# A change to a kernel

A Trainium2 kernel in raw Bass. Each change is traced through the code before it is run; then its result is given, and at the end why.

## The inputs

From the reference program:

~~~python
kernel_name = 'mk_decoder_preln_d2_seqx_r8_1da5e3'
~~~

The reference program's inputs, by name, type and shape:

~~~text
x: float32 [32, 64, 256]
ctx_2048: float32 [32, 64, 256]
L0_attn_wq_codes: float32 [256, 2048]
L0_attn_wq_scales: float32 [8, 2048]
L0_attn_bq: float32 [2048]
L0_attn_wk_codes: float32 [256, 2048]
L0_attn_wk_scales: float32 [8, 2048]
L0_attn_bk: float32 [2048]
L0_attn_wv_codes: float32 [256, 2048]
L0_attn_wv_scales: float32 [8, 2048]
L0_attn_bv: float32 [2048]
L0_attn_wo_codes: float32 [2048, 256]
L0_attn_wo_scales: float32 [64, 256]
L0_attn_bo: float32 [256]
L0_xattn_wq: float32 [256, 2048]
L0_xattn_wk: float32 [256, 512]
L0_xattn_wv: float32 [256, 512]
L0_xattn_wo: float32 [2048, 256]
L0_xattn_wk_ctx: float32 [256, 512]
L0_xattn_wv_ctx: float32 [256, 512]
L0_xattn_q_norm_w: float32 [128]
L0_xattn_k_norm_w: float32 [128]
L0_ffn_w_gate: float32 [256, 1024]
L0_ffn_w_up: float32 [256, 1024]
L0_ffn_w_down: float32 [1024, 256]
L1_attn_Wq: float32 [256, 256]
L1_attn_Wk: float32 [256, 64]
L1_attn_Wv: float32 [256, 64]
L1_attn_Wo: float32 [256, 256]
L1_ffn_gate_weight: float32 [32, 256]
L1_ffn_gate_up_proj: float32 [32, 192, 256]
L1_ffn_down_proj: float32 [32, 256, 96]
L1_ffn_similarity: float32 [32, 32]
~~~

## The kernel

This version passes the check below. Parts that the changes do not touch are left out, as marked.

~~~python
import numpy as np
from contextlib import ExitStack, contextmanager
import concourse.bass as bass
from concourse import mybir
F32 = mybir.dt.float32
F16 = mybir.dt.float16
I32 = mybir.dt.int32
BF16 = mybir.dt.bfloat16
ALU = mybir.AluOpType
ACT = mybir.ActivationFunctionType
AX = mybir.AxisListType
P = 128
B, S, D = 32, 64, 256
TOKENS = B * S
KD = D // P
TILES = TOKENS // P
SUBS = 4
STEPS = TILES // SUBS
TOK = SUBS * P
LN_EPS = 1e-5
class Tally:
    def __init__(self, core, name, per):
        self.sem = core.sem(name)
        self.per = per
    def at(self, i, k):
        return i * self.per + (self.per + k)
    def before(self, i, k):
        return i * self.per + k
# ... lines 29 to 55 left out
        self.ps = ctx.enter_context(nc.psum_tensor("ps", [P, 8, 512], F32))
# ... lines 57 to 59 left out
        self.ident = base.take([P, P], F32)
        self.headmask = base.take([P, 8], F32)
        self.stats = base.take([P, TILES, 6], F32)
        self.meanvar = base.take([P, TILES, 2], F32)
        self.rstd = base.take([P, TILES, 1], F32)
# ... lines 65 to 67 left out
        self.own = self.sem("split_hi")
        self.passed = self.sem("passed")
    def sem(self, name):
        handle = self.nc.alloc_semaphore(name)
        self.sems.append(handle)
        return handle
    @contextmanager
    def stage(self):
        kept, self.sems = self.sems, []
# ... lines 77 to 81 left out
    step = min(CHUNK, src.shape[1])
    return [(src[:, c:c + step], *(p[:, c:c + step] for p in parts)) for c in range(0, src.shape[1], step)]
def stage_weights(core, sp, jobs, first):
    for j, (src, hi, lo) in enumerate(jobs, first):
# ... lines 86 to 88 left out
def split_weights(core, pool, jobs, first, own):
    nc = core.nc
    for j, (src, hi, lo) in enumerate(jobs, first):
        raw = core.staging[0:src.shape[0], j % 2, 0:src.shape[1]]
        pool.wait_ge(core.s_staged[j % 2], 16 * (j // 2 + 1))
        nc.gpsimd.tensor_copy(hi, raw).then_inc(own, 1)
        pool.wait_ge(own, j + 1)
        nc.gpsimd.tensor_tensor(lo, raw, hi, ALU.subtract).then_inc(core.s_split, 1)
        pool.wait_ge(core.s_split, j + 1)
# ... lines 98 to 110 left out
    for _ in range(3):
        step(nc.vector.scalar_tensor_tensor(out=t, in0=out, scalar=-0.5, in1=v, op0=ALU.mult, op1=ALU.mult))
        step(nc.vector.tensor_tensor(u, t, out, ALU.mult))
        step(nc.vector.scalar_tensor_tensor(out=out, in0=u, scalar=1.5, in1=out, op0=ALU.add, op1=ALU.mult))
def measure(core, dve, tile):
    dve.sem_inc(core.passed, 1)
    core.nc.vector.bn_stats(core.stats[:, tile, :], core.x[:, tile, :])
# ... lines 118 to 123 left out
def normalise(core, dve, out, tile):
    return core.nc.vector.tensor_scalar(out, core.x[:, tile, :], core.meanvar[:, tile, 0:1], core.rstd[:, tile, :],
                                        ALU.subtract, ALU.mult)
def spread(ap, n):
    return ap.unsqueeze(len(ap.shape)).broadcast_to([*ap.shape, n])
def steps(engine, body):
    body(0, lambda k: k >= 0)
    with engine.Fori(1, STEPS) as i:
        body(i, lambda k: True)
    body(STEPS, lambda k: k < 0)
def credit(eng, *tallies):
    for t in tallies:
        eng.sem_inc(t.sem, t.per)
def product(nc, out, stationary, moving, start, stop, group=True):
    pairs = [(a, b) for x, a in enumerate(stationary) for y, b in enumerate(moving) if x + y < 2]
    for n, (a, b) in enumerate(pairs):
        last = nc.tensor.matmul(out, a, b, start=start and n == 0, stop=stop and n == len(pairs) - 1,
                                skip_group_check=not group)
    return last
# ... lines 143 to 167 left out
def attn_stage(core, w, jobs=(), first=0):
    nc, ps = core.nc, core.ps
    Q, K, V, SC, T, O, A = 0, 1, 2, 3, 4, 5, (6, 7)
    region = Region(core, AT_ATTN)
    sb = lambda shape, dt=F32: region.take(shape, dt)
    bias, bo = sb([P, 3, ATTN_HEADS]), sb([P, D])
    x_all = [sb([P, STEPS, KD, TOK], F16) for p in range(2)]
    xT = [sb([P, KD, TOK], F16) for p in range(2)]
    xnorm = sb([P, ATTN_RING, D])
# ... lines 177 to 182 left out
    pT = sb([P, 2, TOK])
    oT = [sb([P, 2, TOK], F16) for p in range(2)]
    scores = ps[:, SC, :].rearrange("p (b s k) -> p b s k", b=2, k=S)
    sem = lambda name: core.sem("attn_" + name)
# ... lines 187 to 190 left out
    s_normed, s_turned, s_hi, s_lo, s_biased = (sem(c) for c in ("normed", "x_turned", "x_hi", "x_lo", "biased"))
    tally = lambda name, per: Tally(core, "attn_" + name, per)
# ... lines 193 to 200 left out
    turned = tally("probs_turned", ATTN_HEADS)
# ... lines 202 to 206 left out
    added = tally("added", SUBS)
# ... lines 208 to 311 left out
            def body(i, alive):
                for t in range(ATTN_HEADS):
                    h = t - 1
                    if alive(h):
                        act.wait_ge(shifted.sem, shifted.at(i, h + 1))
                        act.wait_ge(probs.sem, probs.at(i, 2 * h - 2))
                        nc.scalar.activation(e[:, h % 2], shift[:, h % 2], ACT.Exp, scale=ATTN_SCALE).then_inc(exped.sem, 1)
                    h = t - 3
                    if alive(h):
                        act.wait_ge(turned.sem, turned.at(i, h + 1))
                        act.wait_ge(mixed.sem, mixed.at(i, h - 1))
                        nc.scalar.activation(pT[:, h % 2, :], ps[:, T, :], ACT.Copy).then_inc(pT_kept.sem, 1)
                    if alive(t):
                        h, g, s = t, t // ATTN_GROUP, t % ATTN_GROUP
                        act.wait_ge(q_ready.sem, q_ready.at(i, h + 1))
                        act.wait_ge(scored.sem, scored.at(i, h - 1))
                        nc.scalar.activation(qT[:, h % 2, :], ps[:, Q, :], ACT.Identity, bias=bias[:, 0, h:h + 1]).then_inc(q_kept.sem, 1)
                        act.wait_ge(v_ready.sem, v_ready.at(i, t + 1))
                        act.wait_ge(mixed.sem, mixed.at(i, (g - 1) * ATTN_GROUP))
                        nc.scalar.activation(v[:, g % 2, s, :], ps[:, V, :], ACT.Copy).then_inc(v_kept.sem, 1)
                    h = t - 3
                    if alive(h):
                        hh = h % ATTN_HEADS
                        act.wait_ge(mixed.sem, mixed.at(i, h + 1))
                        act.wait_ge(projected.sem, projected.at(i, h - 1))
                        nc.scalar.activation(oT[0][:, h % 2, :], ps[:, O, :], ACT.Identity, bias=bias[:, 2, hh:hh + 1]).then_inc(o_hi.sem, 1)
# ... lines 338 to 451 left out
CROSS_REP = CROSS_HEADS // CROSS_KVH
# ... lines 453 to 456 left out
CROSS_TURNS = 2 + CROSS_KVH
# ... lines 458 to 462 left out
        self.kv = [region.take([P, 4, KD, CROSS_KVH * CROSS_HD], F16) for p in range(2)]
# ... lines 464 to 474 left out
def cross_stage(core, w, jobs=(), first=0):
    nc, ps = core.nc, core.ps
    QP, KVP, TQ, SC, PT, O, ACC, LNB = range(8)
    tally = lambda name, per: Tally(core, "x_" + name, per)
    xn = tally("xn", SUBS)
    xn_turned = tally("xn_turned", SUBS)
    x_hi = tally("x_hi", SUBS)
    x_lo = tally("x_lo", SUBS)
# ... lines 483 to 491 left out
    turned, turn_kept = tally("turned", SUBS * CROSS_TURNS), tally("turn_kept", SUBS * CROSS_TURNS)
# ... lines 493 to 499 left out
    added = tally("added", SUBS)
# ... lines 501 to 504 left out
    with ExitStack() as own:
        def sb(name, shape, dt):
            return region.take(shape, dt)
        xT = [sb(f"xT{p}", [P, 2, KD, P], F16) for p in range(2)]
        cT = [sb(f"cT{p}", [P, 2, KD, P], F16) for p in range(2)]
        xnorm = sb("xnorm", [P, 2, D], F32)
# ... lines 511 to 523 left out
        pT = sb("pT", [P, 2, 2, CROSS_REP * S], F32)
# ... lines 525 to 529 left out
        ident = sb("ident", [P, P], BF16)
# ... lines 531 to 688 left out
        def _(dve):
# ... lines 690 to 702 left out
            def body(i, alive):
# ... lines 704 to 774 left out
        def _(pool):
# ... lines 776 to 781 left out
            for i in range(STEPS + 1):
                alive = (lambda k: k >= 0) if i == 0 else (lambda k: k < 0) if i == STEPS else (lambda k: True)
                for t in range(CROSS_UNITS):
# ... lines 785 to 805 left out
                    if alive(k) and g == 0:
# ... lines 807 to 813 left out
                        nc.gpsimd.tensor_tensor(cT[1][:, s % 2], src, cT[0][:, s % 2], ALU.subtract).then_inc(c_lo.sem, 1)
                        if tile + 2 < TILES:
                            pool.wait_ge(c_lo.sem, c_lo.at(i, s + 1))
                            load_context(tile + 2)
                    if i < STEPS:
                        a, b = (len(jobs) * (i * CROSS_UNITS + t + c) // (STEPS * CROSS_UNITS) for c in (0, 1))
# ... lines 820 to 827 stand in the diff
        self.up = [region.take([P, KD, FFN_FF], F16) for p in range(2)]
        self.down = [region.take([P, FFN_FFT, D], F16) for p in range(2)]
    def jobs(self, core):
# ... lines 831 to 833 left out
                out += chunks(core.ins[name][k * P:(k + 1) * P, :], [q[:, k, :] for q in w])
        for t in range(FFN_FFT):
            out += chunks(core.ins["L0_ffn_w_down"][t * P:(t + 1) * P, :], [q[:, t, :] for q in self.down])
# ... lines 837 to 1021 stand in the diff
class ChannelKeys:
    def __init__(self, core):
        self.rows = Region(core, AT_CHANNEL_K).take([P, CH_RING, CH_SETS, D], F16)
        self.split = core.nc.dram_tensor("ch_keys", (TILES, CH_HEADS, CH_KEYROWS, D), F16, kind="Internal").ap()
    def store(self, sp, tile, hi, lo, sem):
# ... lines 1027 to 1033 left out
def channel_stage(core, keys):
    nc, ps = core.nc, core.ps
    A, T, O = (0, 2), (4, 5, 6), 7
    kp = keys.rows
    region = Region(core, (AT_CHANNEL_K[1], AT_CHANNEL[1]))
    sb = lambda shape, dt=F32: region.take(shape, dt)
    qp = sb([P, CH_RING, CH_SETS, D], F16)
    xnorm = sb([P, D])
    xs = sb([P, 2, 2, D], F16)
    vraw = sb([P, 2, KD, P])
    vz = sb([P, 2, KD, CH_RGS, CH_HALF, 32])
    m = sb([P, 2, CH_RGS, CH_HALF, KD])
    mT = sb([32, 2, P], F16)
    pT = sb([P, 3, CH_RGS, KD, D])
    osb = sb([P, 2, D])
    oo, inv = sb([P, 2, D]), sb([P, 2, D])
    total, part = sb([P, 2, CH_HEADS * D // P]), sb([P, 2, CH_HEADS * D // P])
    od = nc.dram_tensor("ch_out", (TILES, CH_RGS, 2, 32, D), F32, kind="Internal").ap()
    rd = nc.dram_tensor("ch_inverse", (TILES, CH_HEADS, D), F32, kind="Internal").ap()
# ... lines 1053 to 1059 stand in the diff
    def a_first(t):
        return 2 * t + turns(t)
    def a_turn(half):
        t = (half + 1) * CH_HALF
        return 2 * t + turns(t) + (1 if t < CH_SLOTS else 0)
    def a_second(t):
        return 2 * t + turns(t) + 1 + (1 if t > 0 and t % CH_HALF == 0 else 0)
    def bank(user):
        return A[user % 2]
    with nc.Block() as block:
        @block.sync
        def _(sp):
            cols = core.ins["ctxT"].rearrange("(k p) n -> p k n", p=P)
            def load_q(tile, parts):
                sp.wait_ge(s_lo, tile + 1)
                if tile >= CH_RING:
                    sp.wait_ge(s_scoredT, 2 * CH_SETS * (tile - CH_RING + 1))
                for n in parts:
                    p, ch = n // CH_CH, n % CH_CH
                    sp.dma_start(qp[n:P:32, tile % CH_RING], xs[ch:P:CH_CH, tile % 2, p % 2]).then_inc(q_in[tile % 2], 16)
            def load_v(tile):
                if tile >= 2:
                    sp.wait_ge(s_vset, 2 * CH_HALF * (tile - 1))
# ... lines 1083 to 1089 stand in the diff
                sp.dma_start(od[half // 2, :, half % 2], osb[:, half % 2]).then_inc(o_out[half % 2], 16)
            def load_total(tile):
                for n in range(2):
# ... lines 1093 to 1095 left out
                sp.dma_start(total[:, tile % 2], od[tile, :, :, 16:16 + CH_HALF, :].rearrange("c g j (q d) -> (c g) (j q) d", q=CH_CH)).then_inc(t_in[tile % 2], 16)
# ... lines 1097 to 1099 left out
            def load_out(tile):
                sp.wait_ge(i_out[tile % 2], 16 * (tile // 2 + 1))
                if tile >= 2:
                    sp.wait_ge(s_finished, tile - 1)
# ... lines 1104 to 1109 stand in the diff
            for n in range(TILES + 3):
                if 0 <= 2 * n - 1 < CH_HALVES:
                    load_max(2 * n - 1)
                if 0 <= 2 * n - 3 < CH_HALVES:
                    store_out(2 * n - 3)
                if CH_KEYS_AHEAD <= n + 2 < TILES:
                    sp.wait_ge(s_scoredT, 2 * CH_SETS * max(0, n + 2 - CH_RING + 1))
# ... lines 1117 to 1129 left out
                if n + 2 < TILES:
                    load_q(n + 2, range(9, CH_KEYROWS))
                    load_v(n + 2)
                if 0 <= n - 2 < TILES:
# ... lines 1134 to 1201 stand in the diff
                        if g == 0 and b >= 3:
                            act.wait_ge(s_mixed, b - 2)
# ... lines 1204 to 1211 stand in the diff
                        nc.scalar.activation(osb[:, half % 2], ps[:, O, 0:D], ACT.Copy).then_inc(s_okept, 1)
        @block.vector
        def _(dve):
            settle(core, dve, "ch")
            dve.drain().then_inc(s_ones, 1)
            def top(user, t, half_pair):
                dve.wait_ge(s_scored, user + 1)
# ... lines 1219 to 1229 left out
            for t in range(CH_SLOTS + 1):
                if t < CH_SLOTS:
                    top(a_first(t), t, 0)
                if t % CH_HALF == 0 and t > 0:
                    half = t // CH_HALF - 1
                    user = a_turn(half)
# ... lines 1236 to 1246 left out
            measured(TILES - 3)
            for tile in range(TILES - 2, TILES):
                invert(tile)
# ... lines 1250 to 1255 stand in the diff
                if tile >= 2:
                    pool.wait_ge(q_in[tile % 2], 16 * CH_KEYROWS * (tile // 2))
                if tile >= 1:
                    pool.wait_ge(s_lo, tile)
                nc.gpsimd.tensor_scalar(xnorm, core.x[:, tile, :], core.meanvar[:, tile, 0:1], core.rstd[:, tile, :],
                                        ALU.subtract, ALU.mult).then_inc(s_norm, 1)
                pool.wait_ge(s_norm, tile + 1)
                nc.gpsimd.tensor_copy(xs[:, tile % 2, 0], xnorm).then_inc(s_hi, 1)
                pool.wait_ge(s_hi, tile + 1)
                nc.gpsimd.tensor_tensor(xs[:, tile % 2, 1], xnorm, xs[:, tile % 2, 0], ALU.subtract).then_inc(s_lo, 1)
# ... lines 1266 to 1298 left out
class AlibiWeights:
# ... lines 1300 to 1304 left out
    def jobs(self, core):
# ... lines 1306 to 1310 left out
def alibi_stage(core, w, keys):
    nc, ps = core.nc, core.ps
    LNB, QB, KB_, VB, SC, PT, O, ACC = range(8)
    tally = lambda name, per: Tally(core, "al_" + name, per)
    normed, x_lo = tally("normed", SUBS), tally("x_lo", SUBS)
    xn_turned, x_hi = tally("xn_turned", SUBS), tally("x_hi", SUBS)
# ... lines 1317 to 1323 left out
    projected, added = tally("projected", SUBS), tally("added", SUBS)
    s_const, s_zero = core.sem("al_const"), core.sem("al_zero")
    c_in = [core.sem("al_c_in0"), core.sem("al_c_in1")]
    c_out = [core.sem("al_c_out0"), core.sem("al_c_out1")]
    c_hi, c_lo, s_ones, k_in = (core.sem("al_" + c) for c in ("c_hi", "c_lo", "c_ones", "k_in"))
    L_TURN, L_PROJ, L_SCORE, L_PROB, L_PTURN, L_MIX, L_OUT = 1, 2, 4, 5, 7, 7, 8
    region = Region(core, AT_FFN)
    sb = lambda name, shape, dt: region.take(shape, dt)
    xT = [sb(f"xT{p}", [P, 2, KD, P], F16) for p in range(2)]
    xnorm = sb("xnorm", [P, 2, D], F32)
# ... lines 1334 to 1339 left out
    pT = sb("pT", [P, 2, 4, P], F32)
# ... lines 1341 to 1346 left out
    with nc.Block() as block:
        @block.sync
        def _(sp):
            sp.dma_start(bias, core.ins["alibi"]).then_inc(s_const, 16)
            rows = core.ins["ctx_2048"].rearrange("(n p) d -> n p d", p=P)
# ... lines 1352 to 1366 left out
        def _(pe):
            credit(pe, xn_turned, q_ready, k_ready, v_ready, scored, p_turned, mixed, projected)
            def body(i, alive):
                for t in range(ALIBI_UNITS):
# ... lines 1371 to 1412 left out
                    if alive(k):
# ... lines 1414 to 1416 left out
                        for b in range(2):
                            for c in range(4):
                                last = nc.tensor.matmul(ps[c * 32:(c + 1) * 32, O, b * S:(b + 1) * S], v[:, s % SUBS, b, c % 2, :],
                                                        pT[:, k % 2, c, b * S:(b + 1) * S], start=True, stop=True,
                                                        tile_position=(0, c * 32))
# ... lines 1422 to 1546 left out
MOE_SECOND = MOE_TOPK - MOE_PRIMARY
MOE_UNITS = MOE_EXPERTS * MOE_FF // P
# ... lines 1549 to 1552 left out
        self.up = [region.take([P, KD, MOE_UNITS * 2 * P], F16) for p in range(2)]
        self.down = [region.take([P, MOE_UNITS, D], F16) for p in range(2)]
# ... lines 1555 to 1561 left out
def moe_stage(core, w):
    nc, ps = core.nc, core.ps
    G, U, CW, ACC, R = (0, 1), (2, 3), 4, (5, 6), 7
    tally = lambda name, per: Tally(core, "moe_" + name, per)
    normed = tally("normed", SUBS)
# ... lines 1567 to 1573 left out
    gate_ready, up_ready, cw_ready = (tally(c, MOE_UNITS) for c in ("gate_ready", "up_ready", "cw_ready"))
    silu_ready = tally("silu_ready", MOE_UNITS)
    gated, weighed = tally("gated", MOE_UNITS), tally("weighed", MOE_UNITS)
    h_hi, h_lo = tally("h_hi", MOE_UNITS), tally("h_lo", MOE_UNITS)
    down = tally("down", MOE_UNITS)
    added = tally("added", SUBS)
    s_const, s_out, s_setup = core.sem("moe_const"), core.sem("out"), core.sem("moe_setup")
    region = Region(core, AT_MOE)
    sb = lambda shape, dt=F32: region.take(shape, dt)
    xnorm = sb([P, SUBS, D])
    nextT = [sb([P, KD, TOK], F16) for p in range(2)]
    xT = [sb([P, KD, TOK], F16) for p in range(2)]
# ... lines 1586 to 1602 left out
    keep = sb([P, SUBS * MOE_SECOND])
# ... lines 1604 to 1610 left out
    silu = sb([P, 2, TOK])
    h = sb([P, 2, TOK])
    hT = [sb([P, 2, TOK], F16) for p in range(2)]
    def unit(t, lag):
        return t - lag
    with nc.Block() as block:
# ... lines 1617 to 1723 left out
        def _(dve):
# ... lines 1725 to 1783 left out
            def body(i, alive):
                done = 0
# ... lines 1786 to 1790 left out
                for t in range(MOE_UNITS):
# ... lines 1792 to 1833 left out
                    if alive(e):
                        hv = h[:, e % 2, :]
# ... lines 1836 to 1844 left out
                    if alive(e):
                        hv = h[:, e % 2, :]
# ... lines 1847 to 1857 left out
def build(nc, ins, out):
    with ExitStack() as ctx:
        core = Core(nc, ctx, ins, out)
# ... lines 1861 to 1867 left out
        first = [sum(len(j) for j in later[:n]) for n in range(3)]
# ... lines 1869 to 1881 left out
    half = CROSS_HD // 2
# ... lines 1883 to 1908 left out
def kernel(**inputs):
# ... lines 1910 to 1914 left out
    a["ctxT"] = a["ctx_2048"].T
    for n in "qkv":
        a[f"L0_attn_b{n}"] = a[f"L0_attn_b{n}"].reshape(ATTN_HEADS, ATTN_HD).T
# ... lines 1918 to 1923 stand in the diff
    a["L1_ffn_gate_weight"] = a["L1_ffn_gate_weight"].T
    gate_up = a["L1_ffn_gate_up_proj"].reshape(MOE_EXPERTS, 2, MOE_FF, D).transpose(1, 0, 2, 3).reshape(2, MOE_UNITS, P, D)
    a["L1_ffn_gate_up_proj"] = gate_up.transpose(1, 0, 2, 3).reshape(MOE_UNITS * 2 * P, D).T
# ... lines 1927 to 1930 left out
    ins = {name: nc.dram_tensor(f"in_{name}", arrays[f"in_{name}"].shape, mybir.dt.from_np(arrays[f"in_{name}"].dtype),
# ... lines 1932 to 1936 left out
~~~

## The check

Each version is built for the chip and then run in the instruction-level simulator with its race detector on. The run must end, and the outputs must be finite and agree with the reference within bounds. A version can fail by a data race, a semaphore race, a deadlock, NaN or inf, wrong values, a read of memory that it has not written, or a refusal by the build. The simulator fills memory that was never written with NaN and refuses most reads of bytes that still belong to an earlier tile.

## Change 1, to the kernel above

~~~diff
--- before.py
+++ after.py
@@ -820,8 +820,10 @@
                         split_weights(core, pool, jobs[a:b], first + a, core.own)
 FFN_FF = 1024
 FFN_FFT = FFN_FF // P
-FFN_HALF = 512
-FFN_QUARTER = FFN_FF // 4
+FFN_MEMBERS = 4
+FFN_UNITS = STEPS * FFN_FFT
+FFN_SETS = FFN_UNITS // FFN_MEMBERS
+FFN_LAG = 9
 class FfnWeights:
     def __init__(self, region):
         self.gate = [region.take([P, KD, FFN_FF], F16) for p in range(2)]
@@ -837,185 +839,191 @@
         return out
 def ffn_stage(core, w, jobs=(), first=0):
     nc, ps = core.nc, core.ps
-    G, U, T, O, LN = (0, 1), (2, 3), (4, 5), 6, 7
+    G, U, ACC, R = (0, 1), (2, 3), (4, 5), 6
     region = Region(core, AT_FFN)
     sb = lambda shape, dt=F32: region.take(shape, dt)
-    tally = lambda name, per: Tally(core, "ffn_" + name, per)
-    normed, x_turned = tally("normed", SUBS), tally("x_turned", SUBS)
-    x_hi, x_lo = tally("x_hi", SUBS), tally("x_lo", SUBS)
-    gate_ready, up_ready = tally("gate", 2 * SUBS), tally("up", 2 * SUBS)
-    silu_ready = tally("silu", 2 * SUBS)
-    h_ready = tally("h", 2 * SUBS)
-    mag_ready = tally("mag", SUBS)
-    step = tally("step", 11 * SUBS)
-    kept_ready = tally("kept", 4 * SUBS)
-    hT_ready = tally("hT", 2 * SUBS)
-    hT_hi, hT_lo = tally("hT_hi", 2 * SUBS), tally("hT_lo", 2 * SUBS)
-    out_ready, added = tally("out", SUBS), tally("added", SUBS)
-    xnorm = sb([P, 2, D])
-    xT = [sb([P, 2, KD, P], F16) for p in range(2)]
-    silu = sb([P, 2, FFN_HALF])
-    h = sb([P, 2, FFN_FF])
-    mag = sb([P, FFN_FF])
-    beats = sb([P, 3, 2, FFN_QUARTER], F16)
-    wins = sb([P, 2, 2, FFN_QUARTER], F16)
-    votes = sb([P, 4, FFN_QUARTER], F16)
-    kept = sb([P, 2, FFN_FF])
-    hT = [sb([P, FFN_FFT, P], F16) for p in range(2)]
+    xnorm = sb([P, SUBS, D])
+    xT = [sb([P, 2, KD, TOK], F16) for p in range(2)]
+    silu = sb([P, 2, TOK])
+    h = sb([P, 2, FFN_MEMBERS, TOK])
+    mag = sb([P, 2, FFN_MEMBERS, TOK])
+    beats = sb([P, 3, 2, TOK], F16)
+    wins = sb([P, 2, 2, TOK], F16)
+    votes = beats[:, 1:3].rearrange("p a b n -> p (a b) n")
+    hT = [sb([P, FFN_MEMBERS, TOK], F16) for p in range(2)]
+    sem = lambda name: core.sem("ffn_" + name)
+    s_settled, s_normed, s_turned, s_xhi, s_xlo = (sem(c) for c in ("stats", "normed", "turned", "xhi", "xlo"))
+    s_gate, s_up, s_silu, s_h, s_mag = (sem(c) for c in ("gate", "up", "silu", "h", "mag"))
+    s_beats, s_votes, s_kept, s_hi, s_lo, s_down, s_added = (sem(c) for c in ("beats", "votes", "kept", "hi", "lo", "down", "added"))
+    BEATS, VOTES = 4, 7
     with nc.Block() as block:
         @block.sync
         def _(sp):
             stage_weights(core, sp, jobs, first)
         @block.gpsimd
         def _(pool):
-            split_weights(core, pool, jobs, first, core.own)
+            def norm(j):
+                pool.wait_ge(s_turned, KD * j)
+                for s in range(SUBS):
+                    tile = j * SUBS + s
+                    nc.gpsimd.tensor_scalar(xnorm[:, s, :], core.x[:, tile, :], core.meanvar[:, tile, 0:1], core.rstd[:, tile, :],
+                                            ALU.subtract, ALU.mult).then_inc(s_normed, 1)
+            pool.wait_ge(s_settled, 1)
+            norm(0)
+            for e in range(FFN_UNITS + FFN_LAG):
+                if e % FFN_FFT == 0 and e // FFN_FFT + 1 < STEPS:
+                    norm(e // FFN_FFT + 1)
+                k = e - FFN_LAG + 1
+                if 0 <= k < FFN_UNITS:
+                    pool.wait_ge(s_hi, k + 1)
+                    nc.gpsimd.tensor_tensor(hT[1][:, k % FFN_MEMBERS], h[:, k // FFN_MEMBERS % 2, k % FFN_MEMBERS], hT[0][:, k % FFN_MEMBERS],
+                                            ALU.subtract).then_inc(s_lo, 1)
+                if e < FFN_UNITS:
+                    a, b = (len(jobs) * n // FFN_UNITS for n in (e, e + 1))
+                    split_weights(core, pool, jobs[a:b], first + a, core.own)
         @block.vector
         def _(dve):
             settle(core, dve, "ffn")
-            credit(dve, normed, x_lo, h_ready, step, kept_ready, hT_lo, added)
-            def choose_first(i, s):
-                dve.wait_ge(mag_ready.sem, mag_ready.at(i, s + 1))
-                m4 = mag.rearrange("p (g f) -> p f g", f=4)
-                nc.vector.tensor_tensor(beats[:, 0], m4[:, 0:4:2], m4[:, 1:4:2], ALU.is_ge).then_inc(step.sem, 1)
-                nc.vector.tensor_tensor(beats[:, 1], m4[:, 0:2], m4[:, 2:4], ALU.is_ge).then_inc(step.sem, 1)
-                nc.vector.tensor_tensor(beats[:, 2, 0], m4[:, 0], m4[:, 3], ALU.is_ge).then_inc(step.sem, 1)
-                nc.vector.tensor_tensor(beats[:, 2, 1], m4[:, 1], m4[:, 2], ALU.is_ge).then_inc(step.sem, 1)
-            def choose_last(i, s):
-                k = s * 11
-                hv = h[:, s % 2, :]
-                b0, b1, b2 = (beats[:, c] for c in range(3))
-                w0, w1 = (wins[:, c] for c in range(2))
-                dve.wait_ge(step.sem, step.at(i, k + 4))
-                nc.vector.tensor_tensor(w0, b1, b2, ALU.add).then_inc(step.sem, 1)
-                nc.vector.tensor_tensor(w1[:, 0], b1[:, 0], b2[:, 1], ALU.add).then_inc(step.sem, 1)
-                nc.vector.tensor_tensor(w1[:, 1], b1[:, 1], b2[:, 0], ALU.add).then_inc(step.sem, 1)
-                dve.wait_ge(step.sem, step.at(i, k + 7))
-                nc.vector.tensor_tensor(votes[:, 0], b0[:, 0], w0[:, 0], ALU.add).then_inc(step.sem, 1)
-                nc.vector.tensor_tensor(votes[:, 1], w0[:, 1], b0[:, 0], ALU.subtract).then_inc(step.sem, 1)
-                nc.vector.tensor_tensor(votes[:, 2], b0[:, 1], w1[:, 0], ALU.subtract).then_inc(step.sem, 1)
-                nc.vector.tensor_tensor(votes[:, 3], b0[:, 1], w1[:, 1], ALU.add).then_inc(step.sem, 1)
-                dve.wait_ge(step.sem, step.at(i, k + 11))
-                h4 = hv.rearrange("p (g f) -> p g f", f=4)
-                kv = kept[:, s % 2, :].rearrange("p (g f) -> p g f", f=4)
-                dve.wait_ge(hT_ready.sem, hT_ready.at(i, 2 * s - 2))
+            dve.drain().then_inc(s_settled, 1)
+            def x_lo(j, c):
+                dve.wait_ge(s_xhi, KD * j + c + 1)
+                nc.vector.tensor_tensor(xT[1][:, j % 2, c], ps[:, R, :], xT[0][:, j % 2, c], ALU.subtract).then_inc(s_xlo, 1)
+            def gated(k):
+                dve.wait_ge(s_silu, k + 1)
+                dve.wait_ge(s_up, k + 1)
+                if k >= 2 * FFN_MEMBERS:
+                    dve.wait_ge(s_hi, k - 2 * FFN_MEMBERS + 1)
+                    dve.wait_ge(s_lo, k - 2 * FFN_MEMBERS + 1)
+                nc.vector.tensor_tensor(h[:, k // FFN_MEMBERS % 2, k % FFN_MEMBERS], ps[:, U[k % 2], :], silu[:, k % 2], ALU.mult).then_inc(s_h, 1)
+            def compare_pairs(g):
+                m = mag[:, g % 2]
+                dve.wait_ge(s_mag, FFN_MEMBERS * (g + 1))
+                nc.vector.tensor_tensor(beats[:, 0], m[:, 0:4:2], m[:, 1:4:2], ALU.is_ge).then_inc(s_beats, 1)
+                dve.wait_ge(s_kept, FFN_MEMBERS * g)
+                nc.vector.tensor_tensor(beats[:, 1], m[:, 0:2], m[:, 2:4], ALU.is_ge).then_inc(s_beats, 1)
+            def compare_rest(g):
+                m = mag[:, g % 2]
+                nc.vector.tensor_tensor(beats[:, 2, 0], m[:, 0], m[:, 3], ALU.is_ge).then_inc(s_beats, 1)
+                nc.vector.tensor_tensor(beats[:, 2, 1], m[:, 1], m[:, 2], ALU.is_ge).then_inc(s_beats, 1)
+                b1, b2 = beats[:, 1], beats[:, 2]
+                dve.wait_ge(s_beats, BEATS * (g + 1))
+                nc.vector.tensor_tensor(wins[:, 0], b1, b2, ALU.add).then_inc(s_votes, 1)
+                nc.vector.tensor_tensor(wins[:, 1, 0], b1[:, 0], b2[:, 1], ALU.add).then_inc(s_votes, 1)
+                nc.vector.tensor_tensor(wins[:, 1, 1], b1[:, 1], b2[:, 0], ALU.add).then_inc(s_votes, 1)
+            def vote(g):
+                b0, w0, w1 = beats[:, 0], wins[:, 0], wins[:, 1]
+                dve.wait_ge(s_votes, VOTES * g + 3)
+                nc.vector.tensor_tensor(votes[:, 0], b0[:, 0], w0[:, 0], ALU.add).then_inc(s_votes, 1)
+                nc.vector.tensor_tensor(votes[:, 1], w0[:, 1], b0[:, 0], ALU.subtract).then_inc(s_votes, 1)
+                nc.vector.tensor_tensor(votes[:, 2], b0[:, 1], w1[:, 0], ALU.subtract).then_inc(s_votes, 1)
+                nc.vector.tensor_tensor(votes[:, 3], b0[:, 1], w1[:, 1], ALU.add).then_inc(s_votes, 1)
+            def keep(g):
+                dve.wait_ge(s_votes, VOTES * (g + 1))
+                dve.wait_ge(s_mag, FFN_MEMBERS * (g + 1))
                 for f, (least, op) in enumerate(((2.0, ALU.is_ge), (1.0, ALU.is_ge), (0.0, ALU.is_ge), (1.0, ALU.is_le))):
-                    nc.vector.scalar_tensor_tensor(out=kv[:, :, f], in0=votes[:, f], scalar=least, in1=h4[:, :, f], op0=op,
-                                                   op1=ALU.mult).then_inc(kept_ready.sem, 1)
-            def gated(i, s, a):
-                dve.wait_ge(silu_ready.sem, silu_ready.at(i, 2 * s + a + 1))
-                dve.wait_ge(up_ready.sem, up_ready.at(i, 2 * s + a + 1))
-                dve.wait_ge(kept_ready.sem, kept_ready.at(i, 4 * (s - 1)))
-                nc.vector.tensor_tensor(h[:, s % 2, a * FFN_HALF:(a + 1) * FFN_HALF], ps[:, U[a], :], silu[:, a, :],
-                                        ALU.mult).then_inc(h_ready.sem, 1)
-            def body(i, alive):
-                for t in range(SUBS):
-                    if alive(t - 1):
-                        gated(i, t - 1, 0)
-                    if alive(t):
-                        dve.wait_ge(x_turned.sem, x_turned.at(i, t - 1))
-                        normalise(core, dve, xnorm[:, t % 2, :], i * SUBS + t).then_inc(normed.sem, 1)
-                    if alive(t - 2):
-                        choose_first(i, t - 2)
-                    if alive(t):
-                        dve.wait_ge(x_hi.sem, x_hi.at(i, t + 1))
-                        nc.vector.tensor_tensor(xT[1][:, t % 2], ps[:, LN, 0:D].rearrange("p (k q) -> p k q", q=P), xT[0][:, t % 2],
-                                                ALU.subtract).then_inc(x_lo.sem, 1)
-                    if alive(t - 3):
-                        s = t - 3
-                        for a in range(2):
-                            dve.wait_ge(hT_hi.sem, hT_hi.at(i, 2 * s + a + 1))
-                            nc.vector.tensor_tensor(hT[1][:, 4 * a:4 * a + 4, :], ps[:, T[a], :].rearrange("p (t q) -> p t q", q=P),
-                                                    hT[0][:, 4 * a:4 * a + 4, :], ALU.subtract).then_inc(hT_lo.sem, 1)
-                    if alive(t - 1):
-                        gated(i, t - 1, 1)
-                    if alive(t - 2):
-                        choose_last(i, t - 2)
-                    if alive(t - 3):
-                        s = t - 3
-                        tile = core.x[:, i * SUBS + s, :]
-                        dve.wait_ge(out_ready.sem, out_ready.at(i, s + 1))
-                        nc.vector.tensor_tensor(tile, ps[:, O, 0:D], tile, ALU.add).then_inc(added.sem, 1)
-                        dve.wait_ge(added.sem, added.at(i, s + 1))
-                        measure(core, dve, i * SUBS + s)
-            steps(dve, body)
+                    hv = h[:, g % 2, f]
+                    nc.vector.scalar_tensor_tensor(out=hv, in0=votes[:, f], scalar=least, in1=hv, op0=op, op1=ALU.mult).then_inc(s_kept, 1)
+            def add(j):
+                dve.wait_ge(s_down, FFN_FFT * (j + 1))
+                for s in range(SUBS):
+                    tile = core.x[:, j * SUBS + s, :]
+                    nc.vector.tensor_tensor(tile, ps[:, ACC[s // 2], s % 2 * D:(s % 2 + 1) * D], tile, ALU.add).then_inc(s_added, 1)
+            for c in range(KD):
+                x_lo(0, c)
+            for e in range(1, FFN_UNITS + FFN_LAG + 4):
+                g, f = e // FFN_MEMBERS, e % FFN_MEMBERS
+                j, u = (e - FFN_LAG) // FFN_FFT - 1, (e - FFN_LAG) % FFN_FFT
+                if j >= 0 and u == 0:
+                    add(j)
+                if e <= FFN_UNITS:
+                    gated(e - 1)
+                if f == 0 and 0 <= g - 2 < FFN_SETS:
+                    keep(g - 2)
+                if 0 <= g - 1 < FFN_SETS:
+                    if f == 1:
+                        compare_pairs(g - 1)
+                    if f == 2:
+                        compare_rest(g - 1)
+                    if f == 3:
+                        vote(g - 1)
+                if e < FFN_UNITS and e % FFN_FFT in (3, 5) and e // FFN_FFT + 1 < STEPS:
+                    x_lo(e // FFN_FFT + 1, e % FFN_FFT // 2 - 1)
+                if j >= 0 and u < SUBS:
+                    dve.wait_ge(s_added, j * SUBS + u + 1)
+                    measure(core, dve, j * SUBS + u)
         @block.tensor
         def _(pe):
-            credit(pe, x_turned, gate_ready, up_ready, hT_ready, out_ready)
-            def project(i, s, a):
-                for bank, ww, ready in ((G[a], w.gate, gate_ready), (U[a], w.up, up_ready)):
-                    for k in range(KD):
-                        last = product(nc, ps[:, bank, :], [q[:, s % 2, k, :] for q in xT],
-                                       [q[:, k, a * FFN_HALF:(a + 1) * FFN_HALF] for q in ww], k == 0, k == KD - 1)
-                    last.then_inc(ready.sem, 1)
-            def body(i, alive):
-                for t in range(SUBS):
-                    if alive(t - 1):
-                        pe.wait_ge(x_lo.sem, x_lo.at(i, t))
-                        pe.wait_ge(h_ready.sem, h_ready.at(i, 2 * (t - 2) + 1))
-                        project(i, t - 1, 0)
-                    if alive(t - 3):
-                        s = t - 3
-                        pe.wait_ge(kept_ready.sem, kept_ready.at(i, 4 * s + 4))
-                        for a in range(2):
-                            pe.wait_ge(hT_lo.sem, hT_lo.at(i, 2 * (s - 1) + a + 1))
-                            for q in range(4 * a, 4 * a + 4):
-                                last = nc.tensor.transpose(ps[:, T[a], (q % 4) * P:(q % 4 + 1) * P], kept[:, s % 2, q * P:(q + 1) * P],
-                                                           core.ident[:, :])
-                            last.then_inc(hT_ready.sem, 1)
-                    if alive(t):
-                        pe.wait_ge(normed.sem, normed.at(i, t + 1))
-                        pe.wait_ge(x_lo.sem, x_lo.at(i, t))
+            def turn(j, c):
+                pe.wait_ge(s_normed, SUBS * (j + 1))
+                pe.wait_ge(s_xlo, KD * j + c)
+                for s in range(SUBS):
+                    last = nc.tensor.transpose(ps[:, R, s * P:(s + 1) * P], xnorm[:, s, c * P:(c + 1) * P], core.ident)
+                last.then_inc(s_turned, 1)
+            for c in range(KD):
+                turn(0, c)
+            for e in range(FFN_UNITS + FFN_LAG):
+                if e < FFN_UNITS:
+                    j, u = e // FFN_FFT, e % FFN_FFT
+                    if u == 0:
+                        pe.wait_ge(s_xlo, KD * (j + 1))
+                    cols = slice(u * P, (u + 1) * P)
+                    for bank, ww, ready, free in ((G[e % 2], w.gate, s_gate, s_silu), (U[e % 2], w.up, s_up, s_h)):
+                        if e >= 2:
+                            pe.wait_ge(free, e - 1)
                         for k in range(KD):
-                            last = nc.tensor.transpose(ps[:, LN, k * P:(k + 1) * P], xnorm[:, t % 2, k * P:(k + 1) * P], core.ident)
-                        last.then_inc(x_turned.sem, 1)
-                    if alive(t - 1):
-                        pe.wait_ge(h_ready.sem, h_ready.at(i, 2 * (t - 2) + 2))
-                        project(i, t - 1, 1)
-                    if alive(t - 3):
-                        s = t - 3
-                        pe.wait_ge(added.sem, added.at(i, s))
-                        for q in range(FFN_FFT):
-                            if q % 4 == 0:
-                                pe.wait_ge(hT_lo.sem, hT_lo.at(i, 2 * s + q // 4 + 1))
-                            last = product(nc, ps[:, O, 0:D], [z[:, q, :] for z in hT], [z[:, q, :] for z in w.down], q == 0, q == FFN_FFT - 1)
-                        last.then_inc(out_ready.sem, 1)
-            steps(pe, body)
+                            last = product(nc, ps[:, bank, :], [q[:, k, cols] for q in ww], [q[:, j % 2, k, :] for q in xT], k == 0, k == KD - 1)
+                        last.then_inc(ready, 1)
+                    if u in (2, 4) and j + 1 < STEPS:
+                        turn(j + 1, u // 2 - 1)
+                d = e - FFN_LAG
+                if d >= 0:
+                    j, u = d // FFN_FFT, d % FFN_FFT
+                    pe.wait_ge(s_lo, d + 1)
+                    if u == 0:
+                        pe.wait_ge(s_added, SUBS * j)
+                    for s in range(SUBS):
+                        last = product(nc, ps[:, ACC[s // 2], s % 2 * D:(s % 2 + 1) * D], [q[:, d % FFN_MEMBERS, s * P:(s + 1) * P] for q in hT],
+                                       [q[:, u, :] for q in w.down], u == 0 and s % 2 == 0, u == FFN_FFT - 1, group=False)
+                    last.then_inc(s_down, 1)
         @block.scalar
         def _(act):
-            credit(act, x_hi, silu_ready, mag_ready, hT_hi)
-            def gate(i, s, a):
-                act.wait_ge(gate_ready.sem, gate_ready.at(i, 2 * s + a + 1))
-                act.wait_ge(h_ready.sem, h_ready.at(i, 2 * (s - 1) + a + 1))
-                nc.scalar.activation(silu[:, a, :], ps[:, G[a], :], ACT.Silu).then_inc(silu_ready.sem, 1)
-            def body(i, alive):
-                for t in range(SUBS):
-                    if alive(t - 1):
-                        gate(i, t - 1, 0)
-                    if alive(t - 3):
-                        s = t - 3
-                        act.wait_ge(out_ready.sem, out_ready.at(i, s))
-                        for a in range(2):
-                            act.wait_ge(hT_ready.sem, hT_ready.at(i, 2 * s + a + 1))
-                            nc.scalar.activation(hT[0][:, 4 * a:4 * a + 4, :], ps[:, T[a], :].rearrange("p (t q) -> p t q", q=P),
-                                                 ACT.Copy).then_inc(hT_hi.sem, 1)
-                    if alive(t):
-                        act.wait_ge(x_turned.sem, x_turned.at(i, t + 1))
-                        act.wait_ge(up_ready.sem, up_ready.at(i, 2 * (t - 1)))
-                        nc.scalar.activation(xT[0][:, t % 2], ps[:, LN, 0:D].rearrange("p (k q) -> p k q", q=P), ACT.Copy).then_inc(x_hi.sem, 1)
-                    if alive(t - 1):
-                        gate(i, t - 1, 1)
-                        act.wait_ge(h_ready.sem, h_ready.at(i, 2 * t))
-                        act.wait_ge(step.sem, step.at(i, 11 * (t - 2) + 4))
-                        nc.scalar.activation(mag, h[:, (t - 1) % 2, :], ACT.Abs).then_inc(mag_ready.sem, 1)
-            steps(act, body)
+            def x_hi(j, c):
+                act.wait_ge(s_turned, KD * j + c + 1)
+                if j >= 2:
+                    act.wait_ge(s_up, FFN_FFT * (j - 1))
+                nc.scalar.activation(xT[0][:, j % 2, c], ps[:, R, :], ACT.Copy).then_inc(s_xhi, 1)
+            for c in range(KD):
+                x_hi(0, c)
+            for e in range(FFN_UNITS + FFN_LAG):
+                if 1 <= e <= FFN_UNITS:
+                    k = e - 1
+                    g = k // FFN_MEMBERS
+                    act.wait_ge(s_h, k + 1)
+                    if g >= 2:
+                        act.wait_ge(s_beats, BEATS * (g - 1))
+                    nc.scalar.activation(mag[:, g % 2, k % FFN_MEMBERS], h[:, g % 2, k % FFN_MEMBERS], ACT.Abs).then_inc(s_mag, 1)
+                k = e - FFN_LAG + 1
+                if 0 <= k < FFN_UNITS:
+                    act.wait_ge(s_kept, k + 1)
+                    if k >= FFN_MEMBERS:
+                        act.wait_ge(s_down, k - FFN_MEMBERS + 1)
+                    nc.scalar.activation(hT[0][:, k % FFN_MEMBERS], h[:, k // FFN_MEMBERS % 2, k % FFN_MEMBERS], ACT.Copy).then_inc(s_hi, 1)
+                if e < FFN_UNITS:
+                    act.wait_ge(s_gate, e + 1)
+                    if e >= 2:
+                        act.wait_ge(s_h, e - 1)
+                    nc.scalar.activation(silu[:, e % 2], ps[:, G[e % 2], :], ACT.Silu).then_inc(s_silu, 1)
+                    if e % FFN_FFT in (2, 4) and e // FFN_FFT + 1 < STEPS:
+                        x_hi(e // FFN_FFT + 1, e % FFN_FFT // 2 - 1)
 CH_CH = 4
 CH_SETS, CH_RGS, CH_HALF = 8, 4, 4
 CH_SLOTS = TILES * CH_SETS
 CH_HALVES = CH_SLOTS // CH_HALF
 CH_HEADS = CH_SETS * CH_RGS
 CH_KEYROWS = 3 * CH_CH
-CH_ROWS = CH_KEYROWS + 1
-CH_B_LAG, CH_C_LAG = 7, 8
+CH_ROWS = 32
+CH_B_LAG, CH_C_LAG = 13, 16
+CH_WARM, CH_WARM_SLOT = 20, 4
 CH_RING = 4
 CH_SCALE = 0.5
 AT_CHANNEL_K = (26 * KB, 42 * KB)
@@ -1053,7 +1061,7 @@
     sem = lambda name: core.sem("ch_" + name)
     pair = lambda name: [sem(name + "0"), sem(name + "1")]
     q_in, k_in, v_in, m_in, o_out, o_in, t_in, i_out = (pair(c) for c in ("q_in", "k_in", "v_in", "m_in", "o_out", "o_in", "t_in", "i_out"))
-    s_norm, s_hi, s_lo, s_vset, s_ones = (sem(c) for c in ("norm", "hi", "lo", "vset", "ones"))
+    s_norm, s_hi, s_lo, s_vset, s_ones, s_zero = (sem(c) for c in ("norm", "hi", "lo", "vset", "ones", "zero"))
     s_scored, s_maxed, s_scoredT, s_exped, s_mixed, s_okept = (sem(c) for c in ("scored", "maxed", "scoredT", "exped", "mixed", "okept"))
     s_inverse, s_divided, s_finished = sem("inverse"), sem("divided"), sem("finished")
     turns = lambda t: max(0, (t - 1) // CH_HALF)
@@ -1083,7 +1091,7 @@
                 sp.dma_start(vraw[:, tile % 2], cols[:, :, tile * P:(tile + 1) * P]).then_inc(v_in[tile % 2], 16)
             def load_max(half):
                 sp.wait_ge(s_maxed, a_turn(half) + 1)
-                dst = qp[CH_KEYROWS:P:32, half // 2 % CH_RING, half % 2 * CH_HALF:(half % 2 + 1) * CH_HALF]
+                dst = qp[CH_ROWS - 1:P:32, half // 2 % CH_RING, half % 2 * CH_HALF:(half % 2 + 1) * CH_HALF]
                 sp.dma_start(dst.rearrange("g s (u t) -> g s u t", u=KD), mT[:, half % 2]).then_inc(m_in[half % 2], 16)
             def store_out(half):
                 sp.wait_ge(s_okept, half + 1)
@@ -1104,6 +1112,7 @@
                 sp.dma_start(oo[:, tile % 2], od[tile, :, :, 0:16, :].rearrange("c g r d -> (c g) r d")).then_inc(o_in[tile % 2], 16)
                 sp.dma_start(inv[:, tile % 2], rd[tile].unsqueeze(1).broadcast_to([CH_HEADS, CH_CH, D])).then_inc(o_in[tile % 2], 16)
             load_v(0)
+            sp.wait_ge(s_zero, 1)
             for tile in range(2):
                 load_q(tile, range(CH_KEYROWS))
             load_v(1)
@@ -1134,68 +1143,80 @@
                     load_out(n - 2)
         @block.tensor
         def _(pe):
-            def scores(t, user, rgs):
+            def warm(n):
+                for _ in range(n):
+                    nc.tensor.matmul(ps[:, O, :], kp[:, 0, 0, 0:P], kp[:, 0, 0:2, :].rearrange("p s d -> p (s d)"), start=True, stop=True)
+            def scores(t, pair, u):
                 tile, set8 = t // CH_SETS, t % CH_SETS
-                if user >= 2:
-                    pe.wait_ge(s_maxed, user - 1)
-                for u in range(KD):
-                    for n, g in enumerate(rgs):
-                        rows = slice(32 * g, 32 * g + CH_KEYROWS)
-                        last = nc.tensor.matmul(ps[:, bank(user) + n, u * D:(u + 1) * D], qp[rows, tile % CH_RING, set8, u * P:(u + 1) * P],
-                                                kp[rows, tile % CH_RING, set8, :], start=True, stop=True)
-                last.then_inc(s_scored, 1)
-            def scores_turned(t, rgs):
+                user = (a_first, a_second)[pair](t)
+                for n in range(2):
+                    g = 2 * pair + n
+                    rows = slice(32 * g, 32 * g + CH_ROWS - 1)
+                    last = nc.tensor.matmul(ps[:, bank(user) + n, u * D:(u + 1) * D], qp[rows, tile % CH_RING, set8, u * P:(u + 1) * P],
+                                            kp[rows, tile % CH_RING, set8, :], start=True, stop=True)
+                return last
+            def scores_turned(t, pair, u):
                 tile, set8 = t // CH_SETS, t % CH_SETS
-                done = t * CH_RGS + rgs[-1] - len(T) + 1
-                if done > 0:
-                    pe.wait_ge(s_exped, done)
-                for u in range(KD):
-                    for g in rgs:
-                        rows = slice(32 * g, 32 * g + CH_ROWS)
-                        last = nc.tensor.matmul(ps[:, T[(t * CH_RGS + g) % len(T)], u * D:(u + 1) * D], kp[rows, tile % CH_RING, set8, u * P:(u + 1) * P],
-                                                qp[rows, tile % CH_RING, set8, :], start=True, stop=True)
-                last.then_inc(s_scoredT, 1)
-            for t in range(CH_SLOTS + CH_C_LAG):
+                for g in (2 * pair, 2 * pair + 1):
+                    rows = slice(32 * g, 32 * (g + 1))
+                    last = nc.tensor.matmul(ps[:, T[(t * CH_RGS + g) % len(T)], u * D:(u + 1) * D], kp[rows, tile % CH_RING, set8, u * P:(u + 1) * P],
+                                            qp[rows, tile % CH_RING, set8, :], start=True, stop=True)
+                return last
+            pe.wait_ge(s_lo, 2)
+            warm(CH_WARM)
+            for n in range(2 * CH_SLOTS + CH_C_LAG):
+                t, pair = n // 2, n % 2
+                tile = t // CH_SETS
+                b, b_pair = (n - CH_B_LAG) // 2, (n - CH_B_LAG) % 2
                 if t < CH_SLOTS:
-                    tile = t // CH_SETS
-                    if t % CH_SETS == 0:
+                    if n % (2 * CH_SETS) == 0:
                         pe.wait_ge(q_in[tile % 2], 16 * CH_KEYROWS * (tile // 2 + 1))
                         if tile >= CH_KEYS_AHEAD:
                             pe.wait_ge(k_in[tile % 2], 16 * CH_RGS * (tile // 2))
-                    scores(t, a_first(t), (0, 1))
-                if t % CH_HALF == 0 and 0 < t <= CH_SLOTS:
+                    user = (a_first, a_second)[pair](t)
+                    if user >= 2:
+                        pe.wait_ge(s_maxed, user - 1)
+                if 0 <= b < CH_SLOTS:
+                    if b % CH_HALF == 0 and b_pair == 0:
+                        half = b // CH_HALF
+                        pe.wait_ge(m_in[half % 2], 16 * (half // 2 + 1))
+                    done = b * CH_RGS + 2 * b_pair + 2 - len(T)
+                    if done > 0:
+                        pe.wait_ge(s_exped, done)
+                for u in range(KD):
+                    if t < CH_SLOTS:
+                        last = scores(t, pair, u)
+                        if u == KD - 1:
+                            last.then_inc(s_scored, 1)
+                    if 0 <= b < CH_SLOTS:
+                        last = scores_turned(b, b_pair, u)
+                        if u == KD - 1:
+                            last.then_inc(s_scoredT, 1)
+                if pair == 0 and t % CH_HALF == 0 and 0 < t <= CH_SLOTS:
                     half = t // CH_HALF - 1
                     user = a_turn(half)
                     pe.wait_ge(s_maxed, max(user - 1, a_second(t - 1) + 1))
                     nc.tensor.transpose(ps[0:32, bank(user), 0:P], m[:, half % 2].rearrange("p g s u -> p (g s u)"), core.ident).then_inc(s_scored, 1)
-                b = t - CH_B_LAG
-                if 0 <= b < CH_SLOTS:
-                    if b % CH_HALF == 0:
-                        half = b // CH_HALF
-                        pe.wait_ge(m_in[half % 2], 16 * (half // 2 + 1))
-                    scores_turned(b, (0, 1))
-                if t < CH_SLOTS:
-                    scores(t, a_second(t), (2, 3))
-                if 0 <= b < CH_SLOTS:
-                    scores_turned(b, (2, 3))
-                c = t - CH_C_LAG
+                c, u = (n - CH_C_LAG) // 2, (n - CH_C_LAG) % 2
+                if c < 0 and pair == 0:
+                    warm(CH_WARM_SLOT)
                 if 0 <= c < CH_SLOTS:
                     half, j = c // CH_HALF, c % CH_HALF
-                    if j == 0:
-                        pe.wait_ge(s_ones, 3)
-                        pe.wait_ge(s_vset, CH_HALF * (half + 1))
-                        pe.wait_ge(s_okept, half)
-                    pe.wait_ge(s_exped, CH_RGS * (c + 1))
-                    for u in range(KD):
-                        for g in range(CH_RGS):
-                            last = nc.tensor.matmul(ps[32 * g:32 * (g + 1), O, 0:D], vz[:, half % 2, u, g, j, :], pT[:, c % 3, g, u, :],
-                                                    start=j == 0 and u == 0, stop=j == CH_HALF - 1 and u == KD - 1,
-                                                    tile_position=(0, 32 * g), skip_group_check=True)
-                    last.then_inc(s_mixed, 1)
+                    if u == 0:
+                        if j == 0:
+                            pe.wait_ge(s_ones, 3)
+                            pe.wait_ge(s_vset, CH_HALF * (half + 1))
+                            pe.wait_ge(s_okept, half)
+                        pe.wait_ge(s_exped, CH_RGS * (c + 1))
+                    for g in range(CH_RGS):
+                        last = nc.tensor.matmul(ps[32 * g:32 * (g + 1), O, 0:D], vz[:, half % 2, u, g, j, :], pT[:, c % 3, g, u, :],
+                                                start=j == 0 and u == 0, stop=j == CH_HALF - 1 and u == KD - 1,
+                                                tile_position=(0, 32 * g), skip_group_check=True)
+                    if u == KD - 1:
+                        last.then_inc(s_mixed, 1)
         @block.scalar
         def _(act):
-            for t in range(CH_B_LAG, CH_SLOTS + CH_C_LAG + 1):
-                b = t - CH_B_LAG
+            for b in range(CH_SLOTS + CH_HALF):
                 for g in range(CH_RGS):
                     if b < CH_SLOTS:
                         act.wait_ge(s_scoredT, 2 * b + g // 2 + 1)
@@ -1204,8 +1225,8 @@
                         n = b * CH_RGS + g
                         nc.scalar.activation(pT[:, b % 3, g], ps[:, T[n % len(T)], :].rearrange("p (u t) -> p u t", u=KD), ACT.Exp,
                                              scale=CH_SCALE).then_inc(s_exped, 1)
-                    half = (t - CH_C_LAG) // CH_HALF - 1
-                    if g == 1 and (t - CH_C_LAG) % CH_HALF == 0 and half >= 0:
+                    half = (b - 2) // CH_HALF - 1
+                    if g == 0 and (b - 2) % CH_HALF == 0 and 0 <= half < CH_HALVES:
                         act.wait_ge(s_mixed, CH_HALF * (half + 1))
                         if half >= 2:
                             act.wait_ge(o_out[half % 2], 16 * (half // 2))
@@ -1250,6 +1271,7 @@
                 measured(tile)
         @block.gpsimd
         def _(pool):
+            nc.gpsimd.memset(qp.bitcast(F32), 0.0).then_inc(s_zero, 1)
             nc.gpsimd.memset(vz, 0.0).then_inc(s_ones, 1)
             pool.wait_ge(s_ones, 2)
             def norm(tile):
@@ -1918,6 +1940,9 @@
     a["L0_attn_bo"] = np.broadcast_to(a["L0_attn_bo"], (P, D))
     for n in "qk":
         a[f"L0_xattn_{n}_norm_w"] = np.broadcast_to(a[f"L0_xattn_{n}_norm_w"], (P, CROSS_HD))
+    for n in ("gate", "up"):
+        a[f"L0_ffn_w_{n}"] = a[f"L0_ffn_w_{n}"].reshape(D, FFN_FFT // FFN_MEMBERS, P, FFN_MEMBERS).transpose(0, 1, 3, 2).reshape(D, FFN_FF)
+    a["L0_ffn_w_down"] = a["L0_ffn_w_down"].reshape(FFN_FFT // FFN_MEMBERS, P, FFN_MEMBERS, D).transpose(0, 2, 1, 3).reshape(FFN_FF, D)
     a["L1_attn_Wq"] = a["L1_attn_Wq"].reshape(D, ALIBI_KVH, 2, 2, ALIBI_HD).transpose(0, 2, 3, 1, 4).reshape(D, D)
     a["L1_attn_Wo"] = a["L1_attn_Wo"].reshape(ALIBI_KVH, 2, 2, ALIBI_HD, D).transpose(1, 2, 0, 3, 4).reshape(D, D)
     a["L1_attn_Wk"] = np.tile(a["L1_attn_Wk"], (1, 2))
~~~

### Trace

1. Hunks in order.
   - FFN constants: MEMBERS=4, UNITS=8·STEPS, SETS, LAG=9. TILES=16, STEPS=4, so UNITS=32.
   - ffn_stage rewritten: banks G(0,1), U(2,3), ACC(4,5), R 6; new buffers xnorm, xT, silu, h, mag, beats, wins, votes (a view of beats), hT; plain counting semaphores.
   - Channel constants: CH_ROWS 13→32, CH_B_LAG 13 and CH_C_LAG 16 (now in half slots), warm counts 20 and 4.
   - New s_zero; load_max goes to row CH_ROWS-1; sp waits s_zero before the first load_q.
   - Channel PE loop rewritten over n in half slots; warm matmuls into bank O.
   - Channel act loop runs over b, with the osb copy moved to g == 0.
   - Pool memsets qp; the host permutes the FFN weights.

2. FFN: is the votes view over beats safe? `votes = beats[:, 1:3]` is written after `dve.wait_ge(s_votes, VOTES * g + 3)`, when all three wins, the last readers of b1 and b2, have finished. beats[:,0] lies outside the view. The next group's writes to beats[:,1] wait on `s_kept, FFN_MEMBERS * g`. Its write to beats[:,0] follows the previous keep, whose `s_votes, VOTES * (g + 1)` wait covers the four votes. The alias holds.

3. FFN: does the in-place keep collide with mag or the next gated? keep(g) rewrites h[:, g%2] after `s_mag, FFN_MEMBERS * (g + 1)`, so Abs has read it. Act copies h to hT[0] after s_kept k+1, and pool subtracts after s_hi. gated(k) for k≥8 waits s_hi and s_lo k-7, which are the readers of unit k-8 in that slot. Closed by those two waits.

4. FFN: is there a cycle among the queues? Act at e=8 first needs s_h 8, from DVE gated(7) at e=8. That needs s_silu 8 (act e=7) and s_up 8 (PE e=7). DVE then reaches keep(0), which needs s_mag 4 (act e=4) and votes 7 (DVE e=7). Act hi(0) needs s_kept 1, now available. PE d=0 at e=9 needs s_lo 1: pool at e=8. Middle: act hi(12) at e=20 needs s_down 9, which is d=8 at PE e=17; PE there first waits s_added 4. DVE add(0) at e=17 needs s_down 8, from PE e=16, and precedes gated(16). PE at e=17 runs gate and up before d=8 and needs only s_silu 16 and s_h 16. Last: DVE add(3) at e=41 needs s_down 32, from PE e=40. No cycle.

5. FFN: the R bank. turn(j,c) waits s_xlo KD·j+c, the last DVE reader of R; x_hi waits s_turned and x_lo waits s_xhi. Ordered. ACC uses start only for u==0 and s%2==0, so the second half of the bank finds its bits clear and overwrites; that agrees with the Trainium skill's PSUM page on two groups sharing a bank, where only the first matmul issued there clears the bits.

6. Channel: the qp zero fill. `nc.gpsimd.memset(qp.bitcast(F32), 0.0).then_inc(s_zero, 1)` precedes every DMA into qp, since sp waits s_zero before load_q and load_max comes later in sp's order. Rows 12 to 30 of qp are therefore zero. Rows 12 to 31 of kp are filled in lines left out (alibi's ones fill or similar), so their contents cannot be read here. A whole-tile constant fill would make them harmless.

7. Channel: the warm matmuls. `warm` writes ps[:, O, :] at the start and at even n while c<0, that is n<16. The first real user of O is n=16 on the same queue, with start=True. kp slot 0 is reloaded only after s_scoredT reaches tile 0's full count of 16, issued at n=28, later than the warms. s_lo 2 depends only on pool and the initial drain, not on PE. Nothing circular.

8. Channel: does the new lag agree with the O-bank handshake? PE mixes slot c at n=2c+16 (u=0) and n=2c+17 (u=1). At j==0 it waits `pe.wait_ge(s_okept, half)`. First trips: n=16 gives c=0, half=0, wait 0. n=23 gives c=3, u=1 and brings s_mixed to 4. n=24 gives c=4, u=0, j=0, half=1, so PE waits s_okept ≥ 1.

9. Who raises s_okept to 1? Act: `half = (b - 2) // CH_HALF - 1` with `g == 0 and (b - 2) % CH_HALF == 0`. b=2 gives half -1, excluded; b=6 gives half 0. So the first osb copy is in trip b=6, g=0, and it stands after that trip's Exp. Before that Exp comes `act.wait_ge(s_scoredT, 2 * b + g // 2 + 1)`, which is 13. The wait `s_mixed, b - 2` = 4 is met at n=23.

10. When does s_scoredT reach 13? PE issues scores_turned index n-13 in trip n, each with one increment, from n=13. n=13 makes 1; n=24 has index 11 (b=5, pair 1) and makes 12. The 13th is b=6, pair 0, in trip n=25.

11. Could the order inside trip 24 help? The scores and scores_turned run before the mix part, so trip 24 contributes its increment, giving 12. PE then blocks at s_okept 1 before trip 25. Act blocks at s_scoredT 13 before the copy that increments s_okept. Each waits on the other.

12. Could another line release either one? The printed increments of s_okept and s_scoredT are only the act copy and the PE last matmuls. The act lines between the scoredT wait and the Exp are all printed; no copy comes earlier. The old code had no such cycle: the copy for half 0 came at b=5, g=1, and the old trip t=12 issued scores_turned(5) for both pairs before mixing c=4. The new place is one pair too late. The queues are in order, so no schedule avoids it.

13. Does something stop the run before this? sp reaches it with tile 0 and 1 queries loaded and half 0's and 1's maxima due: m_in for half 1 is needed at n=21, from the transpose at n=16, and half 0's at n=13 from n=8. At n=16 PE needs q_in of tile 1, loaded before the loop. DVE's s_scored waits follow scores already issued. So PE arrives at n=24.

14. Weighing. The FFN rewrite traces clean, with the votes alias its riskiest access, closed by the s_votes wait. In the channel stage PE at n=24 and act at b=6 wait on each other, certain on every schedule. The unseen kp fill could matter only for values that are never output. The forecast is a deadlock.

Verdict before the run: it deadlocks (chance of passing: 4 in 100).

### Result

The version deadlocked.

~~~text
DeadlockException: Deadlock detected!
simulate(): machine quiescent with 17 timeline(s) still parked — deadlock:
  core 0 I-13313: parked on SemWait { wait: SyncWait { sync_type: semaphore, id: 132, ant_name: Some("ch_okept"), wait_mode: sem_ge_imm, wait_value: Some(1), wait_reg: None }, receive_overhead_ns: 0 }
  core 0 I-14190: parked on SemWait { wait: SyncWait { sync_type: semaphore, id: 132, ant_name: Some("ch_okept"), wait_mode: sem_ge_imm, wait_value: Some(1), wait_reg: None }, receive_overhead_ns: 12 }
  core 0 I-17941: parked on SemWait { wait: SyncWait { sync_type: semaphore, id: 129, ant_name: Some("ch_scoredT"), wait_mode: sem_ge_imm, wait_value: Some(13), wait_reg: None }, receive_overhead_ns: 4 }
  core 0 I-19234: parked on SemWait { wait: SyncWait { sync_type: semaphore, id: 127, ant_name: Some("ch_scored"), wait_mode: sem_ge_imm, wait_value: Some(29), wait_reg: None }, receive_overhead_ns: 7 }
[cut]
~~~

## Trying a fix

Steps 8 to 12 found it: PE is parked on `ch_okept` 1, act on `ch_scoredT` 13, which trip n=25 supplies. The copy must precede slot 6's Exp and follow the fourth mix. Slot 5, g == 0 supplies both, leaving PE's interleaving and lags intact. The message is cut.

~~~diff
--- before.py
+++ after.py
@@ -1226,6 +1226,6 @@
                         nc.scalar.activation(pT[:, b % 3, g], ps[:, T[n % len(T)], :].rearrange("p (u t) -> p u t", u=KD), ACT.Exp,
                                              scale=CH_SCALE).then_inc(s_exped, 1)
-                    half = (b - 2) // CH_HALF - 1
-                    if g == 0 and (b - 2) % CH_HALF == 0 and 0 <= half < CH_HALVES:
+                    half = (b - 1) // CH_HALF - 1
+                    if g == 0 and (b - 1) % CH_HALF == 0 and 0 <= half < CH_HALVES:
                         act.wait_ge(s_mixed, CH_HALF * (half + 1))
                         if half >= 2:
~~~

For half h the copy follows the first Exp of b=4h+5, whose s_scoredT wait 8h+11 is met in trip 8h+23. That trip also completes s_mixed 4(h+1), so s_okept rises before trip 8h+24 needs it. That trip's s_exped wait, 16h+21, is met by the same Exp. The last copy falls at b=129, inside the range. The remaining risk is a hidden fault: the unseen fill of kp rows 12 to 31, or a race in later trips. Chance of passing: 88 in 100.

The patched version passed the check.

The run confirms that moving the copy one slot earlier cures the fault in the simulator; the patched version was not run on a chip. No wait was added, and the change stays whole. By the code, other places in slot 5 fit too: after g == 1, 2 or 3. One correction to the forecast: "the copy follows the first Exp of b=4h+5" fails for half 31, since b=129 has no Exp. The fill of kp stays unread.

## Why change 1 failed

The rule comes from the code: each engine runs its stream in order, so a wait must not stand before the work that its releaser needs first. Before the change the copy for half 0 stood after slot 5's second Exp, and old trip t=12 issued both pairs of `scores_turned(5)` ahead of its mix. A chip would hang too (not run); the Trainium skill's page on debugging hangs lists unsatisfiable semaphore waits as a cause.

The trace in hindsight. The forecast of a deadlock was right, and for the real cause. Steps 8 to 11 decided it, and they hold. The message gives the two wait values; the count of 12 comes from the code.

One sentence of step 14 is false. It says that the unseen kp fill could matter only for values that are never output, but `scores` contracts over kp rows 0 to 30 of each group and `scores_turned` over all 32. Those rows enter the scores: a NaN there would not be harmless even against the zero rows of qp, and row 31 multiplies the maximum.

Step 6 rests on left-out lines for the kp fill and says so. Step 13 relies partly on left-out sp lines, and the message confirms that PE reached the wait.

The patched version keeps the FFN rewrite, the votes alias, the qp fill and the warm matmuls unchanged, so those doubts are settled for the simulator; a chip is not run.

To carry over. When a change moves a pipeline lag, the order of work in a trip or the place of a handshake, recount at each cross-engine handshake it touches how many increments the producer has issued before its own blocking wait, and compare with what the consumer's queue must pass before it can release that wait.
